# A change to a kernel

A Trainium2 kernel in raw Bass. Each change is traced through the code before it is run; then its result is given, and at the end why.

## The inputs

The reference program's inputs, by name, type and shape:

~~~text
L0_attn_x: float32 [1, 2048, 512]
L0_attn_ln1_g: float32 [512]
L0_attn_ln1_b: float32 [512]
L0_attn_ln2_g: float32 [512]
L0_attn_ln2_b: float32 [512]
L0_attn_tm_decay: float32 [512]
L0_attn_tm_first: float32 [512]
L0_attn_tm_mk: float32 [1, 1, 512]
L0_attn_tm_mv: float32 [1, 1, 512]
L0_attn_tm_mr: float32 [1, 1, 512]
L0_attn_Wk: float32 [512, 512]
L0_attn_Wv: float32 [512, 512]
L0_attn_Wr: float32 [512, 512]
L0_attn_Wo: float32 [512, 512]
L0_attn_cm_mk: float32 [1, 1, 512]
L0_attn_cm_mr: float32 [1, 1, 512]
L0_attn_Wkey: float32 [2048, 512]
L0_attn_Wval: float32 [512, 2048]
L0_attn_Wcr: float32 [512, 512]
L0_ffn_w_gate_up: float32 [4096, 512]
L0_ffn_w_down: float32 [512, 2048]
~~~

## The kernel

This version passes the check below. Parts that the changes do not touch are left out, as marked.

~~~python
from contextlib import ExitStack
import concourse.bass as bass
from concourse import mybir
ALU = mybir.AluOpType
ACT = mybir.ActivationFunctionType
F32 = mybir.dt.float32
F32R = mybir.dt.float32r
P = 128
H = 512
INNER = 2048
TOKENS = 2048
KT = H // P
BT = 512
BLOCKS = TOKENS // BT
SUBS = BT // P
EPS = 1e-5
NO_STATE = 1e38
MATRIX = KT
ITEM_R, ITEM_K, ITEM_V, ITEM_O, ITEM_CR = (n * MATRIX for n in range(5))
ITEMS = 5 * MATRIX
ROWS = 16
# ... lines 22 to 31 left out
def slot_of(kind, b):
    return SLOTTED.index((kind, b)) % SLOTS
def mixed_before(kind, b):
    return len([piece for piece in ORDER[:ORDER.index((kind, b))] if piece[0] != "y"])
PAIRS = BLOCKS // 2
KEY_UNITS = INNER // (2 * P)
GATE_UNITS = INNER // P
KEYS = PAIRS * KEY_UNITS
UNITS = KEYS + PAIRS * GATE_UNITS
FIRST = (0, KEY_UNITS, KEYS, KEYS + GATE_UNITS)
STAGE_COUNT = len(FIRST)
CHUNKS = 2 * KEYS
HALVES = 2 * CHUNKS
SEVEN = 7
HALF = 2 * P
QUARTERS = 4
A11, A12, A22, S1, S2, S3, S4 = range(SEVEN)
B11, B21, B22, T4, T1, T2, T3 = range(SEVEN)
MADE_ORDER = (B11, T3, T2, B21, T1, T4, B22)
def stage_of(u):
    return max(n for n in range(STAGE_COUNT) if FIRST[n] <= u)
def stage_start(u):
    return u in FIRST
def is_key(u):
    return u < KEYS
def chunk_of(u):
    return u if u < KEYS else KEYS + (u - KEYS) // 2
def pair_of_chunk(g):
    return (g // KEY_UNITS) % 2 if g < KEYS else (g - KEYS) // KEY_UNITS
LAG = SUBS // 2
# ... lines 62 to 71 stand in the diff
TILES = SUBS * HALVES
def block_of_half(h):
    return 2 * pair_of_chunk(h // 2) + h % 2
def inner_tiles_by(h):
    g, b = divmod(h, 2)
# ... lines 77 to 86 stand in the diff
def fresh_until(u):
    return len([f for f in FRESH if f < u])
def weights_of(u):
    return u % KEY_UNITS if is_key(u) else KEY_UNITS + (u - KEYS) % GATE_UNITS
def same_parity(us, u):
    return len([f for f in us if f <= u and f % 2 == u % 2])
CACHED = tuple(u for u in range(UNITS) if not is_fresh(u))
VECTORS = ["ln1_g", "ln1_b", "ln2_g", "ln2_b", "tm_first", "tm_mr", "tm_mk", "tm_mv", "cm_mr", "cm_mk"]
MIXES = {"r": 0, "k": 1, "v": 2, "cr": 3, "ck": 4}
def build(nc, x, wts, wide, tall, vectors, identity, out):
    x_blocks = x.rearrange("o (b s p) h -> (o b) p s h", p=P, s=SUBS)
    out_blocks = out.rearrange("o (b s p) h -> (o b) p s h", p=P, s=SUBS)
    with ExitStack() as ctx:
        def sb(name, shape, dt=F32):
            return ctx.enter_context(nc.sbuf_tensor(name, shape, dt))
        def sem(name):
            return ctx.enter_context(nc.semaphore(name))
        ident = sb("ident", [P, P])
        vec = sb("vec", [P, len(VECTORS), KT])
# ... lines 106 to 112 stand in the diff
        moments = sb("moments", [P, SUBS, 6])
        stats1 = sb("stats1", [P, BLOCKS, SUBS, 2])
        stats2 = sb("stats2", [P, SUBS, 2])
        var_eps = sb("var_eps", [P, 2, SUBS])
        rstd1 = sb("rstd1", [P, BLOCKS, 2, SUBS])
        rstd2 = sb("rstd2", [P, SUBS])
        minus_half = sb("minus_half", [P, 2, SUBS])
        TILE = 4 * BT
        AT_OPERAND = 0
        AT_WEIGHTS = AT_OPERAND + BLOCKS * KT * 2 * TILE
# ... lines 123 to 129 left out
        sb("slab", [P, SLAB // 4])
        def at(name, offset, shape, dt=F32):
            return nc.alloc_sbuf_tensor_at(name, shape, dt, offset=base + offset)
        operand = at("operand", AT_OPERAND, [P, SLOTS, KT, 2, BT], F32R)
        weights = at("weights", AT_WEIGHTS, [P, ROWS, 2, 512], F32R)
        landed = at("landed", AT_WEIGHTS, [P, ROWS, 2, 512])
        held = at("held", AT_FEAT, [P, BLOCKS, KT, BT])
        resid = at("resid", AT_RESID, [P, BLOCKS, SUBS, H])
        made = at("made", AT_MADE, [P, RING, BT])
        extra = at("extra", AT_STAGING, [P, 2, BT])
        e2 = at("e2", AT_E2, [P, BT])
# ... lines 141 to 155 left out
        bank = [ctx.enter_context(nc.psum_tensor(f"bank{i}", [P, 512], F32)) for i in range(8)]
        A, B = bank[:4], bank[4:]
# ... lines 158 to 163 left out
        def landing(item):
            return landed[:, item % ROWS, 1, :]
# ... lines 166 to 169 left out
        def right_raw(stage, b):
            return raw[b] if stage else held[:, b]
        def place(kind, b, k, part):
            if kind == "cr" and b == BLOCKS - 1:
                return last_cr[:, k, part, :]
            if kind == "cr":
                return weights[:, (ROW_K, ROW_V)[b % 2] + k, part, :]
            return operand[:, slot_of(kind, b), k, part, :]
        def combined(stage, c, k):
            raw0, raw1 = right_raw(stage, 0), right_raw(stage, 1)
            return {B11: raw0[:, k, :], T2: raw0[:, k, :], B21: raw0[:, k + 2, :], T4: raw0[:, k + 2, :],
                    T1: raw1[:, k, :], B22: raw1[:, k + 2, :], T3: extra[:, k, :]}[c]
# ... lines 182 to 187 left out
        raw_kept = [sem(f"raw_kept{n}") for n in range(2)]
        raw_back = [sem(f"raw_back{n}") for n in range(2)]
        x_onto = [sem(f"x_onto{b}") for b in range(BLOCKS)]
        x1_kept = [sem(f"x1_kept{b}") for b in range(BLOCKS)]
# ... lines 192 to 203 stand in the diff
        r_psum, k_psum, v_psum = sem("r_psum"), sem("k_psum"), sem("v_psum")
        r_gate, k_low, e2_ready, e2_inv = sem("r_gate"), sem("k_low"), sem("e2_ready"), sem("e2_inv")
        g_e2, g_done = sem("g_e2"), sem("g_done")
        o_psum, x1_ready = sem("o_psum"), sem("x1_ready")
        z2_ready, t2_psum = sem("z2_ready"), sem("t2_psum")
# ... lines 209 to 224 left out
        z3_ready, t3_psum, t3_kept = sem("z3_ready"), sem("t3_psum"), sem("t3_kept")
        out_stored = sem("out_stored")
        used = {B11: p1, T3: p7, T2: p6, B21: p2, T1: p5, T4: p4, B22: p3}
        def silu_by(u, n):
            return (4 * u if is_key(u) else 4 * KEYS + 2 * (u - KEYS)) + n + 1
# ... lines 230 to 232 left out
        def _(sp):
            def load(items):
                for item in items:
                    sp.dma_start(landing(item), wts[item]).then_inc(w_loaded[item], 16)
# ... lines 237 to 249 left out
            def load_quart(u):
# ... lines 251 to 255 left out
                sp.dma_start(quart[:, 0:QUARTERS, :], wide[weights_of(u)]).then_inc(quart_loaded, 16)
# ... lines 257 to 267 left out
            def load_fin(j, s):
                if s >= 2:
                    sp.wait_ge(x2_made, SUBS * j + s - 1)
                else:
                    sp.wait_ge(combo_lo, 2 * SEVEN * (2 + j // 2))
                sp.dma_start(fin[j % 2][:, 2 * (s % 2), :], kept_gate[j][:, s, :]).then_inc(fin_loaded[j % 2][s % 2], 16)
                sp.dma_start(fin[j % 2][:, 2 * (s % 2) + 1, :], kept_x1[j][:, s, :]).then_inc(fin_loaded[j % 2][s % 2], 16)
            sp.dma_start(resid[:, 0, 0], x_blocks[0][:, 0, :]).then_inc(x_first[0], 16)
            sp.dma_start(vec[:], vectors).then_inc(vec_loaded, 16)
# ... lines 277 to 279 left out
            load(range(ITEM_R, ITEM_O))
            sp.dma_start(resid[:, 1], x_blocks[1]).then_inc(x_loaded[0], 16)
            load(range(ITEM_O, ITEM_CR))
# ... lines 283 to 302 left out
            for u in range(1, UNITS):
                load_tall(u)
                if u + 1 in FRESH:
                    load_quart(u + 1)
# ... lines 307 to 318 stand in the diff
                        sp.dma_start(out_blocks[b], resid[:, b]).then_inc(out_stored, 16)
            for n in range(TILES - 2 * SUBS, TILES):
                h, s = divmod(n, SUBS)
# ... lines 322 to 326 left out
        def _(pe):
# ... lines 328 to 331 left out
            def product(acc, u, a, c, fresh):
                if stage_start(u):
                    pe.wait_ge(combo_lo, 2 * (SEVEN * stage_of(u) + MADE_ORDER.index(c) + 1))
# ... lines 335 to 340 left out
                return mm
            def features(kind, b, item, row, banks, done, bank_free, by_operand):
                def weight(j, k, part):
# ... lines 344 to 350 stand in the diff
                                bank_free(j)
                            pe.matmul(banks[j][:], weight(j, k, 0), place(kind, b, k, 0), start=k == 0, stop=False)
                            pe.matmul(banks[j][:], weight(j, k, 1), place(kind, b, k, 0), start=False, stop=False)
# ... lines 354 to 358 left out
                                mm.then_inc(done, 1)
                else:
                    for j in range(KT):
# ... lines 362 to 368 stand in the diff
                        mm.then_inc(done, 1)
            def tokens(kind, b, item, row, done, bank_free):
                for s in range(SUBS):
                    bank_free(s)
                    for k in range(KT):
                        if s == 0:
                            pe.wait_ge(item_lo[item // KT], k + 1)
                            pe.wait_ge(op_lo, operand_at(kind, b) + k + 1)
                        mm = three_passes(B[s][:], lambda p: place(kind, b, k, p)[:, s * P:(s + 1) * P],
                                          lambda p: weights[:, row + k, p, :], k == 0, k == KT - 1)
# ... lines 379 to 385 left out
            def first_norm1():
                for s in range(SUBS):
                    pe.wait_ge(z1_ready, s + 1)
                    for k in range(KT):
                        mm = pe.transpose(A[k][:, s * P:(s + 1) * P], resid[:, 0, s, k * P:(k + 1) * P], ident[:])
                        if s == SUBS - 1:
                            mm.then_inc(t1_psum, 1)
            def norm1(b):
                def bank_free(k):
                    pe.wait_ge(op_made, operand_at("v", b - 1) + k + 1)
                pe.wait_ge(z1_ready, SUBS * (b + 1))
                pe.wait_ge(last_taken, KT * b)
                transposes(lambda s: resid[:, b, s, :], A, t1_psum, bank_free)
# ... lines 399 to 421 left out
            def norm2(b):
                def bank_free(k):
                    if b:
                        pe.wait_ge(ck_made, KT * (b - 1) + k + 1)
                        pe.wait_ge(last_taken, KT * (BLOCKS - 1 + b))
# ... lines 427 to 430 left out
            def channel_receptance(b):
                def bank_free(s):
                    if b == 0:
                        pe.wait_ge(op_made, operand_at("y", BLOCKS - 1) + s + 1)
                    elif b == 1:
                        pe.wait_ge(x1_ready, SUBS * (BLOCKS - 1) + s + 1)
                    else:
                        pe.wait_ge(sr_ready, SUBS * (b - 1) + s + 1)
                tokens("cr", b, ITEM_CR, ROW_CR, cr_psum, bank_free)
            def out_tile(n):
# ... lines 441 to 445 left out
                after = [j for j in range(BLOCKS) if NORM3_AFTER[j] <= n < NORM3_AFTER[j] + SUBS]
                if after:
                    pe.wait_ge(t3_kept, SUBS * after[0] + n - NORM3_AFTER[after[0]] + 1)
# ... lines 449 to 456 left out
            def norm3(j):
                pe.wait_ge(z3_ready, SUBS * (j + 1))
                for n in range(NORM3_AFTER[j], NORM3_AFTER[j] + SUBS):
                    s = n % SUBS
                    pe.wait_ge(added, n - SUBS + 1)
                    for k in range(KT):
                        mm = pe.transpose(A[s][:, k * P:(k + 1) * P], fin[j % 2][:, s, k * P:(k + 1) * P], ident[:])
                    mm.then_inc(t3_psum, 1)
            def unit(u):
                def some(slot):
                    for n in tiles_in(u, slot):
                        out_tile(n)
# ... lines 469 to 484 left out
                else:
                    pe.wait_ge(gated, 2 * (u - KEYS))
# ... lines 487 to 495 left out
                product(Z, u, A22, T4, False).then_inc(p4, 1)
                pe.wait_ge(v_summed, u + 1)
                product(Y, u, S4, B22, False).then_inc(p3, 1)
# ... lines 499 to 530 left out
        def _(act):
            def matrix_hi(item):
                for k in range(KT):
                    act.wait_ge(w_loaded[item + k], 16)
                    act.activation(weights[:, (item + k) % ROWS, 0, :], landing(item + k), ACT.Copy).then_inc(w_hi, 1)
# ... lines 536 to 539 left out
            def rest_of(kind, b):
                n, m = operand_at(kind, b), MIXES[kind]
                transposed, beta = (t2_psum, 3) if kind == "cr" else (t1_psum, 1)
                for k in range(KT):
# ... lines 544 to 547 left out
                    act.activation(made_at(n + k)[:, 1:BT], A[k][:, 0:BT - 1], ACT.Identity,
                                   bias=vec[:, beta, k:k + 1], scale=rest_g[:, m, k:k + 1]).then_inc(rest_part, 1)
            def rest_of_ck(b):
                act.wait_ge(t2_psum, KT * (b + 1))
                for k in range(KT):
                    act.wait_ge(op_made, operand_at("cr", b) + k + 1)
                    if b + 1 < BLOCKS:
                        act.wait_ge(last_taken, KT * (BLOCKS - 1 + b) + k + 1)
                    act.activation(held[:, b, k, 1:BT], A[k][:, 0:BT - 1], ACT.Identity, bias=vec[:, 3, k:k + 1],
                                   scale=rest_g[:, MIXES["ck"], k:k + 1]).then_inc(ck_rest, 1)
# ... lines 558 to 598 left out
            def channel_receptance(b):
                if b == 0:
                    act.wait_ge(op_made, operand_at("y", BLOCKS - 1) + KT)
                else:
                    act.wait_ge(o_psum, SUBS * BLOCKS)
                if b == 3:
                    act.wait_ge(gate_kept[1], 16)
                for s in range(SUBS):
                    act.wait_ge(cr_psum, SUBS * b + s + 1)
                    act.activation(sr_tiles(b)[:, s, :], B[s][:], ACT.Sigmoid).then_inc(sr_ready, 1)
# ... lines 609 to 630 left out
            def combo_hi_of(stage, c):
                if stage:
                    act.wait_ge(used[c], FIRST[stage])
                else:
                    act.wait_ge(o_psum, SUBS * BLOCKS)
                if c in (T1, T2, T3, T4):
                    act.wait_ge(t_made, 8 * stage + 2 * ((T3, T1, T2, T4).index(c) + 1))
# ... lines 638 to 642 left out
                else:
                    act.wait_ge(t3_kept, 2 * SUBS * (stage - 1))
                for k in range(2):
                    act.activation(combo[:, c, k, 0, :], combined(stage, c, k), ACT.Copy).then_inc(combo_hi, 1)
# ... lines 647 to 674 left out
            def norm3(j):
                act.wait_ge(t3_psum, SUBS * (j + 1))
                for n in range(NORM3_AFTER[j], NORM3_AFTER[j] + SUBS):
                    s = n % SUBS
                    act.activation(raw[j % 2][:, :, s * P:(s + 1) * P], A[s][:].rearrange("p (k t) -> p k t", k=KT),
                                   ACT.Copy).then_inc(t3_kept, 1)
            def unit(u):
                after = stage_of(u + 1) if u + 1 < UNITS and stage_start(u + 1) else None
                act.wait_ge(p1, u + 1)
                if u:
                    act.wait_ge(silu_done, silu_by(u - 1, 3 if is_key(u - 1) else 1))
# ... lines 686 to 728 left out
                for j in range(BLOCKS):
                    if u == NORM3_UNIT[j]:
                        norm3(j)
            act.wait_ge(vec_loaded, 16)
            matrix_hi(ITEM_R)
            act.wait_ge(const_done, 7)
            mixed("r", 0)
            matrix_hi(ITEM_K)
# ... lines 737 to 742 left out
            matrix_hi(ITEM_O)
# ... lines 744 to 752 left out
            mixed("cr", 0)
            rest_of_ck(0)
            mix_hi("y", BLOCKS - 1)
            mixed("cr", 1)
            rest_of_ck(1)
            channel_receptance(0)
            mixed("cr", 2)
# ... lines 760 to 769 stand in the diff
            channel_receptance(2)
            combo_hi_of(0, T1)
            combo_hi_of(0, T4)
            combo_hi_of(0, B22)
            channel_receptance(3)
# ... lines 775 to 778 left out
        def _(dve):
            def constants():
                dve.wait_ge(vec_loaded, 16)
                dve.tensor_scalar(minus_bonus[:], vec[:, 4, :], NO_STATE, -1.0, ALU.add, ALU.mult).then_inc(const_done, 1)
                for ms, gain in ((slice(0, 3), 0), (slice(3, 5), 2)):
                    n = ms.stop - ms.start
                    share = vec[:, 5 + ms.start:5 + ms.stop, :]
                    g, beta = (vec[:, i:i + 1, :].broadcast_to((P, n, KT)) for i in (gain, gain + 1))
                    dve.tensor_tensor(whole_g[:, ms, :], share, g, ALU.mult).then_inc(const_done, 1)
                    dve.tensor_tensor(whole_b[:, ms, :], share, beta, ALU.mult).then_inc(const_done, 1)
                dve.wait_ge(const_done, 5)
                for ms, gain in ((slice(0, 3), 0), (slice(3, 5), 2)):
                    n = ms.stop - ms.start
                    dve.tensor_tensor(rest_g[:, ms, :], vec[:, gain:gain + 1, :].broadcast_to((P, n, KT)),
                                      whole_g[:, ms, :], ALU.subtract).then_inc(const_done, 1)
            def var_of_both(var, s, done):
                dve.tensor_scalar(var_eps[:, 0, s], var, EPS, None, ALU.add).then_inc(done, 1)
                dve.tensor_scalar(var_eps[:, 1, s], var, 1.0 + EPS, EPS * EPS, ALU.mult, ALU.add).then_inc(done, 1)
            def first_norm1():
# ... lines 798 to 804 left out
                for s in range(SUBS):
# ... lines 806 to 812 left out
                    var_of_both(stats1[:, 0, s, 1:2], slice(s, s + 1), first_var)
# ... lines 814 to 816 left out
            def norm_stats(n, tile_of, stats, again=False):
# ... lines 818 to 823 left out
                if again:
                    var_of_both(stats[:, :, 1], slice(None), ln_var)
                else:
                    dve.tensor_scalar(var_eps[:, 0], stats[:, :, 1], EPS, None, ALU.add).then_inc(ln_var, 1)
            def norm1_stats(b):
                dve.wait_ge(x_loaded[b - 1], 16)
                norm_stats(b, lambda s: resid[:, b, s, :], stats1[:, b], again=True)
            def norm1_tile(b, s):
                dve.tensor_scalar(resid[:, b, s, :], resid[:, b, s, :], stats1[:, b, s, 0:1],
                                  rstd1[:, b, 1, s:s + 1], ALU.subtract, ALU.mult).then_inc(z1_ready, 1)
            def norm1(b):
                dve.wait_ge(ln_rstd, b)
# ... lines 836 to 860 stand in the diff
                    dve.scalar_tensor_tensor(out=tile[:, 1:BT], in0=A[k][:, 1:BT], scalar=share, in1=tile[:, 1:BT],
                                             op0=ALU.mult, op1=ALU.add)
                    dve.scalar_tensor_tensor(out=tile[:, 0:1], in0=A[k][:, 0:1], scalar=share,
                                             in1=first_column(b, m, k), op0=ALU.mult, op1=ALU.add).then_inc(op_made, 1)
# ... lines 865 to 871 stand in the diff
                    dve.scalar_tensor_tensor(out=tile[:, 1:BT], in0=A[k][:, 1:BT], scalar=share, in1=tile[:, 1:BT],
# ... lines 873 to 880 stand in the diff
                                      ALU.subtract).then_inc(item_lo[item // KT], 1)
            def wkv_weight(b):
                for j in range(KT):
# ... lines 884 to 887 left out
                    dve.tensor_tensor(gate, gate, e2[:], ALU.mult).then_inc(g_e2, 1)
                    dve.wait_ge(g_e2, n)
                    dve.wait_ge(e2_inv, n)
                    dve.tensor_tensor(gate, B[j][:], gate, ALU.mult).then_inc(g_done, 1)
            def gated_value(b):
                n = operand_at("y", b)
                for j in range(KT):
# ... lines 895 to 897 left out
                    dve.tensor_tensor(made_at(n + j), B[j][:], gate_tile_of(b, j), ALU.mult).then_inc(op_made, 1)
            def back_to_first(b):
                dve.reciprocal(back[:, b, :], rstd1[:, b, 1, :]).then_inc(back_part, 1)
                dve.wait_ge(back_part, b + 1)
                dve.tensor_tensor(back[:, b, :], rstd1[:, b, 0, :], back[:, b, :], ALU.mult).then_inc(back_ready, 1)
            def output(b):
                dve.wait_ge(back_ready, b + 1)
                for s in range(SUBS):
                    dve.wait_ge(o_psum, SUBS * b + s + 1)
                    dve.scalar_tensor_tensor(out=resid[:, b, s, :], in0=resid[:, b, s, :], scalar=back[:, b, s:s + 1],
# ... lines 908 to 913 stand in the diff
                if b >= 2:
                    dve.wait_ge(op_made, operand_at("y", b) + KT)
                if b == BLOCKS - 1:
                    dve.wait_ge(gate_kept[0], 16)
                for s in range(SUBS):
                    dve.tensor_scalar(held[:, b, s, :], resid[:, b, s, :], stats2[:, s, 0:1], rstd2[:, s:s + 1],
                                      ALU.subtract, ALU.mult).then_inc(z2_ready, 1)
            def sums(u):
                done = 4 * fresh_until(u)
                dve.wait_ge(quart_loaded, 16 * (fresh_until(u) + 1))
                dve.tensor_tensor(quart[:, 4, :], quart[:, 0, :], quart[:, 3, :], ALU.add).then_inc(sums_done, 1)
                dve.tensor_tensor(quart[:, 6, :], quart[:, 1, :], quart[:, 0, :], ALU.subtract).then_inc(sums_done, 1)
                dve.wait_ge(sums_done, done + 1)
                dve.tensor_tensor(quart[:, 5, :], quart[:, 4, :], quart[:, 1, :], ALU.subtract).then_inc(sums_done, 1)
                dve.wait_ge(sums_done, done + 3)
                dve.tensor_tensor(quart[:, 7, :], quart[:, 2, :], quart[:, 5, :], ALU.subtract).then_inc(sums_done, 1)
            def right_sums(stage):
                if stage == 0:
                    dve.wait_ge(item_lo[ITEM_CR // KT], KT)
                    dve.wait_ge(ck_made, 2 * KT)
                elif stage == 1:
                    dve.wait_ge(raw_back[0], 16)
                    dve.wait_ge(raw_back[1], 16)
                else:
                    dve.wait_ge(t3_kept, 2 * SUBS * (stage - 1))
                raw0, raw1 = right_raw(stage, 0), right_raw(stage, 1)
                for k in range(2):
                    dve.tensor_tensor(extra[:, k, :], raw1[:, k + 2, :], raw1[:, k, :],
                                      ALU.subtract).then_inc(t_made, 1)
                for k in range(2):
                    dve.tensor_tensor(raw1[:, k, :], raw1[:, k, :], raw0[:, k, :],
                                      ALU.subtract).then_inc(t_made, 1)
            def combo_lo_of(stage, c):
                for k in range(2):
                    dve.wait_ge(combo_hi, 2 * (SEVEN * stage + MADE_ORDER.index(c)) + k + 1)
                    dve.tensor_tensor(combo[:, c, k, 1, :], combined(stage, c, k), combo[:, c, k, 0, :].bitcast(F32),
                                      ALU.subtract).then_inc(combo_lo, 1)
            def make_t2(stage):
                dve.wait_ge(combo_lo, 2 * (SEVEN * stage + MADE_ORDER.index(B11) + 1))
                dve.wait_ge(t_made, 8 * stage + 4)
                for k in range(2):
                    dve.tensor_tensor(combined(stage, T2, k), combined(stage, B22, k), combined(stage, T1, k),
                                      ALU.subtract).then_inc(t_made, 1)
            def make_t4(stage):
                dve.wait_ge(combo_lo, 2 * (SEVEN * stage + MADE_ORDER.index(B21) + 1))
                dve.wait_ge(t_made, 8 * stage + 6)
                for k in range(2):
                    dve.tensor_tensor(combined(stage, T4, k), combined(stage, B21, k), combined(stage, T2, k),
                                      ALU.subtract).then_inc(t_made, 1)
            def accumulate(n):
# ... lines 964 to 967 left out
                if h // 2 in FIRST[:2]:
                    dve.wait_ge(x1_kept[b], 16)
                    dve.tensor_copy(tile, A[s][:]).then_inc(added, 1)
                else:
                    dve.tensor_tensor(tile, A[s][:], tile, ALU.add).then_inc(added, 1)
            def make_x2(j, s):
                tile = resid[:, j, s, :]
                dve.wait_ge(fin_loaded[j % 2][s % 2], 32 * (2 * (j // 2) + s // 2 + 1))
                dve.wait_ge(added, SUBS * (2 * KEY_UNITS * (j // 2 + 1) - 2 + j % 2) + s + 1)
                dve.tensor_tensor(tile, tile, fin[j % 2][:, 2 * (s % 2), :], ALU.mult).then_inc(x2_gated, 1)
                dve.wait_ge(x2_gated, SUBS * j + s + 1)
                dve.tensor_tensor(tile, tile, fin[j % 2][:, 2 * (s % 2) + 1, :], ALU.add).then_inc(x2_made, 1)
            def x2_sums(j, s):
# ... lines 981 to 986 stand in the diff
                dve.wait_ge(ln_stats, SUBS * (2 * BLOCKS + j + 1))
                dve.tensor_scalar(var_eps[:, 0], stats2[:, :, 1], EPS, None, ALU.add).then_inc(ln_var, 1)
            def norm3(j, s):
                dve.wait_ge(ln_rstd, 2 * BLOCKS + j)
                dve.wait_ge(x2_made, SUBS * (j + 1))
                dve.tensor_scalar(fin[j % 2][:, s, :], resid[:, j, s, :], stats2[:, s, 0:1], rstd2[:, s:s + 1],
# ... lines 993 to 1008 stand in the diff
                if u == 0:
                    dve.wait_ge(sr_ready, SUBS * BLOCKS)
                elif is_key(u - 1):
                    dve.wait_ge(silu_done, silu_by(u - 1, 1))
                dve.tensor_tensor(Z[:], Y[:], seventh[:], ALU.add).then_inc(z_seeded, 1)
            def sum_v(u):
                dve.wait_ge(p5, u + 1)
                dve.tensor_tensor(V[:], Y[:], seventh[:], ALU.add).then_inc(v_summed, 1)
            def gate(u, b):
                n = 2 * (u - KEYS) + b
# ... lines 1019 to 1023 left out
                tile = made_at(4 * KEYS + n)
                dve.tensor_tensor(tile, (Z, V)[b][:], tile, ALU.mult).then_inc(gated, 1)
            def unit(u):
                after = stage_of(u + 1) if u + 1 < UNITS and stage_start(u + 1) else None
                def some(slot):
# ... lines 1029 to 1093 stand in the diff
                norm2(b - 1)
                if b + 1 < BLOCKS:
                    mix("r", b + 1)
            mix("cr", 0)
# ... lines 1098 to 1100 left out
            mix("cr", 1)
            last_token(1, 1)
            mix_ck(1)
            mix("cr", 2)
            last_token(1, 2)
            mix_ck(2)
            right_sums(0)
            output(BLOCKS - 1)
            norm2_stats(BLOCKS - 1)
            combo_lo_of(0, B11)
            norm2(BLOCKS - 1)
            make_t2(0)
            combo_lo_of(0, T3)
            sums(0)
            combo_lo_of(0, T2)
            mix("cr", 3)
            mix_ck(3)
            combo_lo_of(0, B21)
            make_t4(0)
            combo_lo_of(0, T1)
            combo_lo_of(0, T4)
# ... lines 1122 to 1127 left out
        def _(pool):
            def matrix_lo(item, rows=range(KT)):
                for k in rows:
                    row = (item + k) % ROWS
                    pool.wait_ge(w_hi, item + k + 1)
                    pool.tensor_tensor(weights[:, row, 1, :], landing(item + k), weights[:, row, 0, :].bitcast(F32),
                                       ALU.subtract).then_inc(item_lo[item // KT], 1)
            def x_added(b):
                pool.wait_ge(z2_ready, SUBS * (b + 1))
                pool.dma_start(resid[:, b], x_blocks[b], accum_op=ALU.add).then_inc(x_onto[b], 16)
            def operand_lo(kind, b, tiles=range(KT)):
                n = operand_at(kind, b)
                for k in tiles:
                    pool.wait_ge(op_hi, n + k + 1)
                    pool.tensor_tensor(place(kind, b, k, 1), made[:, (n + k) % RING, :],
                                       place(kind, b, k, 0).bitcast(F32), ALU.subtract).then_inc(op_lo, 1)
# ... lines 1144 to 1148 left out
            def norm1(b):
                pool.wait_ge(ln_var, 2 * b)
                pool.tensor_tensor(rstd1[:, b], var_eps[:], minus_half[:], ALU.pow).then_inc(ln_rstd, 1)
            def norm(n):
                pool.wait_ge(ln_var, BLOCKS + n - 1)
                pool.tensor_tensor(rstd2[:], var_eps[:, 0], minus_half[:, 0], ALU.pow).then_inc(ln_rstd, 1)
            def unit_left_lo(u, part):
                pool.wait_ge(left_hi, 2 * fresh_until(u) + part + 1)
                for a in ((0, 1), (2,)) if part == 0 else ((3, 4), (5, 6)):
                    n = len(a)
                    lo = pool.tensor_tensor(left[u % 2][:, 1, a[0]:a[0] + n, :], quart[:, a[0] + 1:a[0] + 1 + n, :],
                                            left[u % 2][:, 0, a[0]:a[0] + n, :].bitcast(F32), ALU.subtract)
                lo.then_inc(left_lo, 1)
            def load_left(u):
# ... lines 1163 to 1165 left out
                for part, a in ((0, slice(0, 3)), (1, slice(3, SEVEN))):
                    pool.dma_start(left[u % 2][:, :, a, :],
                                   kept_left[weights_of(u)][:, :, a, :]).then_inc(left_loaded[u % 2][part], 16)
            def unit_right_lo(u):
                for t in (2 * u, 2 * u + 1) if is_key(u) else (KEYS + u,):
                    g, i = t // 2, t % 2
                    pool.wait_ge(right_hi, t + 1)
                    pool.tensor_tensor(right[:, g % 2, i, 1, :], tall_staged[i][:],
                                       right[:, g % 2, i, 0, :].bitcast(F32), ALU.subtract).then_inc(right_lo, 1)
            def inner_lo_tile(n, h, i):
                pool.wait_ge(inner_hi, n + 1)
                pool.tensor_tensor(inner[:, h % 4, i, 1, :], made_at(n), inner[:, h % 4, i, 0, :].bitcast(F32),
                                   ALU.subtract).then_inc(inner_lo, 1)
            def gated_lo(u):
# ... lines 1180 to 1185 stand in the diff
                    gated_lo(u - 1)
                if u + 1 in FRESH:
                    unit_left_lo(u + 1, 0)
                if is_key(u):
                    unit_right_lo(u)
                if u + 1 in FRESH:
                    unit_left_lo(u + 1, 1)
# ... lines 1193 to 1199 stand in the diff
                        inner_lo_tile(4 * u + n, 2 * u + KEY_TILES[n][0], KEY_TILES[n][1])
# ... lines 1201 to 1222 stand in the diff
                x_added(b - 1)
            matrix_lo(ITEM_CR)
            operand_lo("cr", 0)
            operand_lo("y", BLOCKS - 1)
            operand_lo("cr", 1)
            operand_lo("cr", 2)
            norm(2 * BLOCKS - 1)
# ... lines 1230 to 1232 left out
            operand_lo("cr", 3)
# ... lines 1234 to 1236 left out
def kernel(**inputs):
# ... lines 1238 to 1252 left out
    wide = [quarters(w_key[n * HALF:n * HALF + P], w_key[n * HALF + P:(n + 1) * HALF]) for n in range(KEY_UNITS)]
# ... lines 1254 to 1271 left out
~~~

## The check

Each version is built for the chip and then run in the instruction-level simulator with its race detector on. The run must end, and the outputs must be finite and agree with the reference within bounds. A version can fail by a data race, a semaphore race, a deadlock, NaN or inf, wrong values, a read of memory that it has not written, or a refusal by the build. The simulator fills memory that was never written with NaN and refuses most reads of bytes that still belong to an earlier tile.

## Change 1, to the kernel above

~~~diff
--- before.py
+++ after.py
@@ -62,10 +62,10 @@
 def tiles_until(u):
     if u < KEYS:
         return 2 * SUBS * u
-    return SUBS * (u + KEYS - 1) - LAG
+    return SUBS * (u + KEYS - 1) - (LAG if u > KEYS else 0)
 def tiles_in(u, slot):
     first, last = (tiles_until(u - 1), tiles_until(u)) if u else (0, 0)
-    if u == KEYS:
+    if u == KEYS + 1:
         return (first + slot // 2,) if slot % 2 == 0 else ()
     share = (last - first) // 4
     return tuple(range(first + share * slot, first + share * (slot + 1)))
@@ -77,10 +77,15 @@
     if g < KEYS:
         return 4 * g + 2 * b + 2
     return 4 * KEYS + 4 * (g - KEYS) + 2 + b + 1
-FIN_UNIT = (KEY_UNITS + 1, KEY_UNITS + 3, KEYS + 3, KEYS + 7)
-NORM3_UNIT = tuple(u + 3 for u in FIN_UNIT)
+NORM_PIECES = 7
+FIRST_PIECE = (2 * (KEY_UNITS + 1), 2 * (KEY_UNITS + 2) + 1, 2 * (KEYS + 3) + 1, 2 * (KEYS + 7) + 1)
+def piece_at(j, piece):
+    return FIRST_PIECE[j] + piece * (1 if j < PAIRS else 2)
+def piece_unit(j, piece):
+    return piece_at(j, piece) // 2
+NORM3_UNIT = tuple(piece_unit(j, NORM_PIECES - 1) for j in range(BLOCKS))
 NORM3_AFTER = tuple(tiles_until(u) for u in NORM3_UNIT)
-SUMS_UNIT = (None, 4, KEYS - 1, FIRST[3] - 4)
+SUMS_UNIT = (None, 4, KEYS - 2, FIRST[3] - 2)
 FRESH = tuple(u for u in range(UNITS) if stage_of(u) % 2 == 0)
 def is_fresh(u):
     return stage_of(u) % 2 == 0
@@ -106,7 +111,6 @@
         whole_g = sb("whole_g", [P, len(MIXES), KT])
         rest_g = sb("rest_g", [P, len(MIXES), KT])
         whole_b = sb("whole_b", [P, len(MIXES), KT])
-        last_z = sb("last_z", [P, 2 * (BLOCKS - 1), KT])
         edge = sb("edge", [P, BLOCKS - 1, len(MIXES), KT])
         back = sb("back", [P, BLOCKS, SUBS])
         minus_bonus = sb("minus_bonus", [P, KT])
@@ -192,12 +196,13 @@
         gate_kept = [sem(f"gate_kept{b}") for b in range(BLOCKS)]
         w_hi = sem("w_hi")
         item_lo = [sem(f"item_lo{n}") for n in range(ITEMS // KT)]
+        last_r_lo = sem("last_r_lo")
         const_done = sem("const_done")
         ln_moments, ln_stats, ln_var = sem("ln_moments"), sem("ln_stats"), sem("ln_var")
         ln_rstd, half_set = sem("ln_rstd"), sem("half_set")
         first_var, first_rstd = sem("first_var"), sem("first_rstd")
         z1_ready, t1_psum = sem("z1_ready"), sem("t1_psum")
-        last_taken, edge_part, edge_ready = sem("last_taken"), sem("edge_part"), sem("edge_ready")
+        last_taken = sem("last_taken")
         rest_part, ck_rest, ck_made = sem("rest_part"), sem("ck_rest"), sem("ck_made")
         back_part, back_ready = sem("back_part"), sem("back_ready")
         op_made, op_hi, op_lo = sem("op_made"), sem("op_hi"), sem("op_lo")
@@ -307,12 +312,12 @@
                 if u in FRESH:
                     keep_left(u)
                 for j in range(BLOCKS):
-                    if u == FIN_UNIT[j] - 1:
+                    if u == piece_unit(j, 0) - 1:
                         load_fin(j, 0)
                         load_fin(j, 1)
-                    if u == FIN_UNIT[j]:
-                        load_fin(j, 2)
-                        load_fin(j, 3)
+                    for s in (2, 3):
+                        if u == piece_unit(j, s - 1):
+                            load_fin(j, s)
                 if u == FIRST[3] + 4:
                     for b in range(2):
                         sp.wait_ge(added, SUBS * (2 * (KEYS + KEY_UNITS)))
@@ -344,7 +349,10 @@
                     return weights[:, row + k, part, j * P:(j + 1) * P]
                 if by_operand:
                     for k in range(KT):
-                        pe.wait_ge(item_lo[item // KT], k + 1)
+                        if k < KT - 1:
+                            pe.wait_ge(item_lo[item // KT], k + 1)
+                        else:
+                            pe.wait_ge(last_r_lo, 1)
                         pe.wait_ge(op_hi, operand_at(kind, b) + k + 1)
                         for j in range(KT):
                             if k == 0:
@@ -362,7 +370,8 @@
                         bank_free(j)
                         for k in range(KT):
                             if j == 0:
-                                pe.wait_ge(item_lo[item // KT], k + 1)
+                                if b == 0:
+                                    pe.wait_ge(item_lo[item // KT], k + 1)
                                 pe.wait_ge(op_lo, operand_at(kind, b) + k + 1)
                             mm = three_passes(banks[j][:], lambda p: weight(j, k, p),
                                               lambda p: place(kind, b, k, p), k == 0, k == KT - 1)
@@ -760,10 +769,10 @@
             rest_of_ck(2)
             combo_hi_of(0, B11)
             combo_hi_of(0, T3)
+            channel_receptance(1)
             combo_hi_of(0, T2)
             unit_left_hi(0, 0)
             unit_left_hi(0, 1)
-            channel_receptance(1)
             mixed("cr", 3)
             rest_of_ck(3)
             combo_hi_of(0, B21)
@@ -836,25 +845,21 @@
                 for s in range(SUBS):
                     norm1_tile(b, s)
             def last_token(norm, b):
-                transposed, ms, beta = ((t1_psum, slice(0, 3), 1), (t2_psum, slice(3, 5), 3))[norm]
-                n = (BLOCKS - 1) * norm + b
-                wide = (P, ms.stop - ms.start, KT)
+                transposed, ms, beta = ((t1_psum, (0, 1, 2), 1), (t2_psum, (3, 4), 3))[norm]
                 for k in range(KT):
                     dve.wait_ge(transposed, KT * b + k + 1)
-                    dve.tensor_copy(last_z[:, n, k:k + 1], A[k][:, BT - 1:BT]).then_inc(last_taken, 1)
-                dve.wait_ge(last_taken, KT * (n + 1))
-                dve.tensor_tensor(edge[:, b, ms, :], rest_g[:, ms, :],
-                                  last_z[:, n:n + 1, :].broadcast_to(wide), ALU.mult).then_inc(edge_part, 1)
-                dve.wait_ge(edge_part, n + 1)
-                dve.tensor_tensor(edge[:, b, ms, :], edge[:, b, ms, :],
-                                  vec[:, beta:beta + 1, :].broadcast_to(wide), ALU.add).then_inc(edge_ready, 1)
+                    for m in ms:
+                        taken = dve.scalar_tensor_tensor(out=edge[:, b, m, k:k + 1], in0=A[k][:, BT - 1:BT],
+                                                         scalar=rest_g[:, m, k:k + 1], in1=vec[:, beta, k:k + 1],
+                                                         op0=ALU.mult, op1=ALU.add)
+                    taken.then_inc(last_taken, 1)
             def first_column(b, m, k):
                 return (edge[:, b - 1, m, k:k + 1] if b else whole_b[:, m, k:k + 1])
             def mix(kind, b):
                 n, m = operand_at(kind, b), MIXES[kind]
                 parts = KT * mixed_before(kind, b)
                 if b:
-                    dve.wait_ge(edge_ready, b + (BLOCKS - 1 if kind == "cr" else 0))
+                    dve.wait_ge(last_taken, KT * (b + (BLOCKS - 1 if kind == "cr" else 0)))
                 for k in range(KT):
                     dve.wait_ge(rest_part, parts + k + 1)
                     tile, share = made_at(n + k), whole_g[:, m, k:k + 1]
@@ -865,7 +870,7 @@
             def mix_ck(b):
                 m = MIXES["ck"]
                 if b:
-                    dve.wait_ge(edge_ready, b + BLOCKS - 1)
+                    dve.wait_ge(last_taken, KT * (b + BLOCKS - 1))
                 for k in range(KT):
                     dve.wait_ge(ck_rest, KT * b + k + 1)
                     tile, share = held[:, b, k, :], whole_g[:, m, k:k + 1]
@@ -873,8 +878,13 @@
                                              op0=ALU.mult, op1=ALU.add)
                     dve.scalar_tensor_tensor(out=tile[:, 0:1], in0=A[k][:, 0:1], scalar=share,
                                              in1=first_column(b, m, k), op0=ALU.mult, op1=ALU.add).then_inc(ck_made, 1)
-            def matrix_lo(item):
-                for k in range(KT):
+            def last_of_r_lo():
+                row = KT - 1
+                dve.wait_ge(w_hi, row + 1)
+                dve.tensor_tensor(weights[:, row, 1, :], landing(row), weights[:, row, 0, :].bitcast(F32),
+                                  ALU.subtract).then_inc(last_r_lo, 1)
+            def matrix_lo(item, tiles=range(KT)):
+                for k in tiles:
                     row = (item + k) % ROWS
                     dve.wait_ge(w_hi, item + k + 1)
                     dve.tensor_tensor(weights[:, row, 1, :], landing(item + k), weights[:, row, 0, :].bitcast(F32),
@@ -908,6 +918,7 @@
                                              in1=B[s][:], op0=ALU.mult, op1=ALU.add).then_inc(x1_ready, 1)
             def norm2_stats(b):
                 dve.wait_ge(x1_ready, SUBS * (b + 1))
+                dve.wait_ge(ln_rstd, BLOCKS - 1 + b)
                 norm_stats(BLOCKS + b, lambda s: resid[:, b, s, :], stats2)
             def norm2(b):
                 dve.wait_ge(ln_rstd, BLOCKS + b)
@@ -981,6 +992,8 @@
                 dve.wait_ge(x2_made, SUBS * j + s + 1)
                 dve.bn_stats(moments[:, s, :], resid[:, j, s, :]).then_inc(x2_moments, 1)
             def x2_stats(j):
+                if j:
+                    dve.wait_ge(z3_ready, SUBS * j)
                 for s in range(SUBS):
                     dve.wait_ge(x2_moments, SUBS * j + s + 1)
                     dve.bn_aggr(stats2[:, s, :], moments[:, s, :]).then_inc(ln_stats, 1)
@@ -993,16 +1006,17 @@
                                   ALU.subtract, ALU.mult).then_inc(z3_ready, 1)
             def last_norm(u, slot):
                 for j in range(BLOCKS):
-                    piece = 2 * (u - FIN_UNIT[j]) + slot
-                    if 0 <= piece < SUBS:
-                        make_x2(j, piece)
-                    if 0 < piece <= SUBS:
-                        x2_sums(j, piece - 1)
-                    if piece == SUBS:
-                        x2_stats(j)
-                    if SUBS < piece <= SUBS + 2:
-                        norm3(j, 2 * (piece - SUBS - 1))
-                        norm3(j, 2 * (piece - SUBS - 1) + 1)
+                    for piece in range(NORM_PIECES):
+                        if piece_at(j, piece) == 2 * u + slot:
+                            if piece < SUBS:
+                                make_x2(j, piece)
+                            if 0 < piece <= SUBS:
+                                x2_sums(j, piece - 1)
+                            if piece == SUBS:
+                                x2_stats(j)
+                            if piece > SUBS:
+                                norm3(j, 2 * (piece - SUBS - 1))
+                                norm3(j, 2 * (piece - SUBS - 1) + 1)
             def seed(u):
                 dve.wait_ge(p6, u + 1)
                 dve.wait_ge(seventh_copied, u + 1)
@@ -1029,65 +1043,64 @@
                     for n in tiles_in(u, slot):
                         accumulate(n)
                 some(0)
-                if u == SUMS_UNIT[2]:
-                    right_sums(2)
                 if after is not None:
                     combo_lo_of(after, B11)
                 seed(u)
+                if stage_start(u) and u:
+                    combo_lo_of(stage_of(u), T4)
+                    combo_lo_of(stage_of(u), B22)
                 if u + 1 in FRESH:
                     sums(u + 1)
+                if is_key(u):
+                    last_norm(u, 0)
+                some(1)
                 if after is not None:
                     make_t2(after)
-                last_norm(u, 0)
-                some(1)
+                sum_v(u)
                 if after is not None:
                     combo_lo_of(after, T3)
-                sum_v(u)
-                for stage in (1, 3):
-                    if u == SUMS_UNIT[stage]:
-                        right_sums(stage)
+                if u in SUMS_UNIT:
+                    right_sums(SUMS_UNIT.index(u))
                 some(2)
-                last_norm(u, 1)
                 if after is not None:
                     combo_lo_of(after, T2)
                     combo_lo_of(after, B21)
-                    make_t4(after)
                 if not is_key(u):
                     gate(u, 0)
                     gate(u, 1)
                 some(3)
+                last_norm(u, 1)
                 if after is not None:
+                    make_t4(after)
                     combo_lo_of(after, T1)
-                    combo_lo_of(after, T4)
-                    combo_lo_of(after, B22)
             first_norm1()
             dve.wait_ge(const_done, 7)
+            last_of_r_lo()
             mix("r", 0)
-            matrix_lo(ITEM_K)
+            matrix_lo(ITEM_K, range(2))
             mix("k", 0)
+            matrix_lo(ITEM_K, range(2, KT))
+            norm1_stats(1)
             matrix_lo(ITEM_V)
+            norm1(1)
             mix("v", 0)
             last_token(0, 0)
-            norm1_stats(1)
             wkv_weight(0)
-            norm1(1)
+            norm1_stats(2)
             for b in range(2):
                 back_to_first(b)
-            norm1_stats(2)
             mix("r", 1)
             for b in range(1, BLOCKS):
                 gated_value(b - 1)
                 mix("k", b)
-                if b == 1:
-                    norm1(2)
-                    back_to_first(2)
-                    norm1_stats(3)
+                if b + 1 < BLOCKS:
+                    norm1(b + 1)
+                    back_to_first(b + 1)
                 mix("v", b)
                 if b + 1 < BLOCKS:
                     last_token(0, b)
                 if b == 1:
-                    norm1(3)
-                    back_to_first(3)
+                    norm1_stats(3)
                 output(b - 1)
                 norm2_stats(b - 1)
                 wkv_weight(b)
@@ -1180,6 +1193,9 @@
                 for b in range(2):
                     inner_lo_tile(4 * KEYS + 2 * (u - KEYS) + b, 2 * chunk_of(u) + b, u % 2)
             def unit(u):
+                for j in range(BLOCKS):
+                    if 2 * u == piece_at(j, SUBS) + 1:
+                        norm(2 * BLOCKS + j)
                 if u + 1 in CACHED:
                     load_left(u + 1)
                 if u > KEYS:
@@ -1193,7 +1209,7 @@
                 if not is_key(u):
                     unit_right_lo(u)
                 for j in range(BLOCKS):
-                    if u == FIN_UNIT[j] + 2:
+                    if 2 * u == piece_at(j, SUBS):
                         norm(2 * BLOCKS + j)
                 if is_key(u):
                     for n in range(4):
@@ -1201,22 +1217,20 @@
             pool.memset(minus_half[:], -0.5).then_inc(half_set, 1)
             pool.wait_ge(half_set, 1)
             first_norm1()
-            matrix_lo(ITEM_R, range(3))
-            operand_lo("r", 0, range(1))
-            matrix_lo(ITEM_R, range(3, KT))
-            operand_lo("r", 0, range(1, KT))
+            matrix_lo(ITEM_R, range(KT - 1))
+            operand_lo("r", 0)
             operand_lo("k", 0)
+            norm1(1)
             operand_lo("v", 0)
-            norm1(1)
-            matrix_lo(ITEM_O)
             norm1(2)
             operand_lo("r", 1)
+            matrix_lo(ITEM_O)
             for b in range(1, BLOCKS):
                 operand_lo("y", b - 1)
                 operand_lo("k", b)
+                operand_lo("v", b)
                 if b == 1:
                     norm1(3)
-                operand_lo("v", b)
                 norm(BLOCKS + b - 1)
                 if b + 1 < BLOCKS:
                     operand_lo("r", b + 1)
~~~

### Trace

1. Hunks in order.
- `tiles_until`/`tiles_in`: the out-tile schedule at units 16 and 17.
- `FIN_UNIT` becomes `piece_at`; `NORM3_UNIT`, `NORM3_AFTER` and `SUMS_UNIT` move.
- `last_z` goes. `last_r_lo` is added. `edge_part` and `edge_ready` go.
- SP: `load_fin` timing, s=2 and s=3 separately.
- PE: row 3 of R waits on `last_r_lo`; `item_lo` is waited on only at b==0 in the else branch.
- ACT: `channel_receptance(1)` comes earlier.
- DVE: `last_token` writes `edge` directly; mixes wait on `last_taken`; `last_of_r_lo`; `matrix_lo` tiles; a `norm2_stats` wait; an `x2_stats` wait; `last_norm`; unit order; prologue order.
- Pool: `norm` placement, prologue order.

2. Constants: KEY_UNITS=8, GATE_UNITS=16, KEYS=16, UNITS=48, FIRST=(0,8,16,32).
Tiles: `tiles_until(15)`=120, (16)=124, (17)=4·32−2=126, (18)=130. Unit 16 takes 120..123, one per slot. Unit 17 takes 124 and 125 at slots 0 and 2. Unit 18 takes 126..129. No tile is lost or doubled.
Tiles 122 and 123 move earlier; they are half 30, needing 4·15+2=62 inner tiles, the last of them from unit 15. Tile 128 (half 32) stays in unit 18. The schedule is sound.

3. Pieces: j0 at 18..24, j1 at 21..27, j2 at 39,41..51, j3 at 47,49..59. Slot 0 is called only for key units. Does that drop a piece? j2 and j3 are all odd, thus slot 1; j0 and j1 lie in units 9..13, all key. None is dropped.
`x2_gated` order: at 21, j0 s=3 (count 4) precedes j1 s=0 (count 5). At 47, j2 is past its four. Counts match `SUBS * j + s + 1`.

4. Can `moments` be overwritten while j0 aggregates? At 22 the j loop issues `x2_sums(0,3)`, `x2_stats(0)`, then `x2_sums(1,0)` writing `moments[:,0]`. `x2_stats` has `dve.wait_ge(ln_stats, ...)` before it ends, which orders it.
`stats2` and `rstd2`: stats of j1 at 25 follow norm3 of j0 at 23 and 24, and `z3_ready` 4 is waited on. j2 stats at 47 need 8 (reached at 27). j3 stats at 55 need 12 (reached at 51). `dve.wait_ge(z3_ready, SUBS * j)` closes it without a hang.

5. Pool `norm(8+j)`: j0 piece 22 gives unit 11, mid. j1 25 gives unit 13 start, j2 47 unit 24 start, j3 55 unit 28 start. Each runs once. It waits `ln_var` BLOCKS+n−1 = 11 for n=8: six from norm1, four from norm2, one new. Correct.
Could the unit-24 stop block DVE's unit 23 end? DVE `some(3)` there is tile 149, half 37, chunk 18, made in units 20 and 21; the last of its low parts comes from `gated_lo(21)` in Pool unit 22. No cycle. j0 in unit 11: DVE emits the stats in slot 0 and uses the rstd in slot 1; slots between use unit-10 inner tiles. No cycle.

6. `load_fin`: j0 s=2 at SP unit 9, s=3 at 10; j1 s=2 and s=3 at 11; j2 at 20 and 21. s=3 of j1 waits `x2_made` 6, made at piece 22 (unit 11), and is consumed at 24 (unit 12). The prior pair on that semaphore was fully awaited (32) before `x2_made` rose, so two loads do not mix. Overwriting `fin[0]` for j2 waits `combo_lo` 42, which follows `t3_kept` 8, which follows PE's reads.
At SP unit 8, `load_fin(0,0)` waits `combo_lo` 28, now reached in DVE unit 8 after `seed(8)`. `load_tall(8)` was issued before that wait.

7. T4/B22 low parts after `seed(u)`: `seed(8)` needs p6, i.e. T2. The printed PE tail does T4, then `v_summed`, then B22. The DVE makes both low parts before `sum_v(8)`, so PE gets T4 and B22. The count order follows `MADE_ORDER`.
`make_t4` now follows the gates and `some(3)`. Would ACT sit in `combo_hi_of(after, T4)` before giving the silu that `gate(31, ·)` needs? ACT's unit body (lines 686 to 728) is left out; not guessed at.
The later reads of `raw` in unit 8 or 16 precede ACT `norm3` in units 12 and 25.

8. `right_sums(2)` in unit 14 waits `t3_kept` 8. NORM3_UNIT=(12,13,25,29), NORM3_AFTER=(96,104,158,174). PE norm3(1) waits `added` up to 104, done by unit 13. `right_sums(3)` in unit 30 needs 16: norm3(3) waits `added` up to 174 and `tiles_until(29)`=174. Reachable.

9. `last_token`: in0 is one PSUM operand, scalar and in1 are SBUF [P,1]; legal. `rest_g` is ready by `const_done` 7. Only the last of 3 (or 2) operations increments. Does it cover the earlier ones? VectorE's queue is strict FIFO, the Trainium skill says (ScalarE/VectorE), and an increment attached to the engine instruction fires at completion. The held-start and same-engine read-after-write warning concerns readers: mixes wait `last_taken` KT·(b) or KT·(b+3), the total after n=b−1 or b+2. The same counts free the banks for PE. Rounding is the same two operations.

10. `last_r_lo`: DVE waits `w_hi` 4 and turns row 3 into its low part; Pool does rows 0..2, so `item_lo[0]` ends at 3. PE waits k+1 up to 3, then `last_r_lo`. For b>0 PE already passed the weight waits at b=0 in its own order. K's halves give `item_lo[1]` 2+2. Nothing printed waits for `item_lo[0]` 4.

11. `var_eps` has one writer stream. `norm1_stats(2)` follows norm1(1) (`ln_rstd` 1). `norm1_stats(3)` follows norm1(2). `norm2_stats(0)` follows `norm1_stats(3)` directly, without norm1(3) between: Pool could still be reading. `dve.wait_ge(ln_rstd, BLOCKS - 1 + b)` = 3 closes it. Pool reaches norm1(3) after `operand_lo("v", 1)`, whose mix precedes on DVE: no hang. norm(4) waits `ln_var` 7 = 6+1. For b=3 the wait is 6, given by norm(6).
Pool norm1(1) sits after `operand_lo("k", 0)`; DVE's mix k 0 precedes norm1(1). Pool norm1(2) waits for stats after `wkv_weight(0)`, whose R and K operands are already split. `matrix_lo(ITEM_O)` later is first needed for y 0. `back_part` order 0,1,2,3 holds, and norm1(3) in trip 2 precedes its back and its mixes.

12. ACT `channel_receptance(1)` before T2: PE's cr 1 needs `x1_ready` up to 16 (`output(3)`) and `op_lo` cr 1, both before DVE's wait for T2. If PE's norm2(3) comes first, it needs DVE's norm2(3), after B11 only. No cycle in sight; `sr_tiles(1)` memory is left out.

13. Every traced place closes. The riskiest new access is `norm2_stats(0)` writing `var_eps` behind Pool's norm1(3), closed by the new `ln_rstd` wait. The remaining doubt is a deadlock from ACT's unseen unit order around T4, or a reused region behind `sr_tiles(1)`. The forecast is a pass.

Verdict before the run: it passes the check (chance of passing: 82 in 100).

### Result

The version passed the check. It also gave the right result on a Trainium2 chip.

## Why change 1 passed

A near version deadlocked:

~~~text
DeadlockException: Deadlock detected!
simulate(): machine quiescent with 31 timeline(s) still parked — deadlock:
  core 0 I-10785: parked on SemWait { wait: SyncWait { sync_type: semaphore, id: 169, ant_name: Some("op_hi"), wait_mode: sem_ge_imm, wait_value: Some(25), wait_reg: None }, receive_overhead_ns: 35 }
  core 0 I-6407: parked on SemWait { wait: SyncWait { sync_type: semaphore, id: 171, ant_name: Some("r_psum"), wait_mode: sem_ge_imm, wait_value: Some(5), wait_reg: None }, receive_overhead_ns: 8 }
[cut]
~~~

From that version to this one:

~~~diff
--- before.py
+++ after.py
@@ -371,5 +371,6 @@
                         for k in range(KT):
                             if j == 0:
-                                pe.wait_ge(item_lo[item // KT], k + 1)
+                                if b == 0:
+                                    pe.wait_ge(item_lo[item // KT], k + 1)
                                 pe.wait_ge(op_lo, operand_at(kind, b) + k + 1)
                             mm = three_passes(banks[j][:], lambda p: weight(j, k, p),
~~~

The weak place is the low part of R's last weight row. `last_of_r_lo` now makes it on the Vector queue and increments `last_r_lo`. Pool's call shrinks to `matrix_lo(ITEM_R, range(KT - 1))`, so `item_lo[0]` ends at 3. In the kernel before, Pool's two calls covered all four rows and brought it to 4, which kept the unconditional wait harmless.

In the near version, the else branch of `features` waits `item_lo[item // KT]` for `k + 1` on every block. R in block 1 reaches k = 3 at j = 0 and asks for 4, which no instruction ever gives. Block 0 had already brought `r_psum` to 4. The parked wait for `r_psum` 5 is the first R tile of block 1, exactly the one that cannot finish. The wait for `op_hi` 25 is likely downstream.

`if b == 0:` removes that wait for later blocks. The weights stay ordered: in block 0 the tensor queue has already waited for counts 1 to 3 and for `pe.wait_ge(last_r_lo, 1)`, and later blocks read the same rows after it. K's split calls still add 2 + 2 = 4.

The deciding rule comes from the code and the message: a semaphore wait needs as many increments as it asks for. That block 0 of R takes the `by_operand` branch is inferred, since the call is not printed.

The trace in hindsight. The forecast was right. Step 10 decided it: it counts `item_lo[0]` ending at 3, sees that block 0 already passed the weight waits, and notes that nothing printed waits for 4. It did not name `if b == 0:` as the closing line, and step 13 ranked the `var_eps` reuse as riskier; that wait was not tested by the near version. Steps 7 and 12 rested on left-out lines, the scalar unit order around T4 and the memory behind `sr_tiles(1)`. The pass settles both doubts in the simulator; on the chip it shows only that the result was right.

To carry over. When one of several increments of a semaphore moves to another semaphore, recount the old one's final value and check every wait on it, including those in branches taken only by later blocks.
